# A change to a kernel

A Trainium2 kernel in raw Bass. Each change is traced through the code before it is run; then its result is given, and at the end why.

## The inputs

From the reference program:

~~~python
kernel_name = 'mk_decoder_preln_d1_seqx_r8_6d1da4'
~~~

The reference program's inputs, by name, type and shape:

~~~text
x: float32 [4, 512, 128]
ctx_1024: float32 [4, 77, 128]
mask_BxS2_ik0: int32 [4, 77]
L0_attn_Wq: float32 [128, 128]
L0_attn_bq: float32 [128]
L0_attn_Wk: float32 [128, 128]
L0_attn_bk: float32 [128]
L0_attn_Wv: float32 [128, 128]
L0_attn_bv: float32 [128]
L0_attn_Wo: float32 [128, 128]
L0_attn_bo: float32 [128]
L0_xattn_Wq: float32 [128, 128]
L0_xattn_bq: float32 [128]
L0_xattn_Wk: float32 [128, 128]
L0_xattn_bk: float32 [128]
L0_xattn_Wv: float32 [128, 128]
L0_xattn_bv: float32 [128]
L0_ffn_gate_weight: float32 [8, 128]
L0_ffn_w_gate: float32 [8, 64, 128]
L0_ffn_w_up: float32 [8, 64, 128]
L0_ffn_w_down: float32 [8, 128, 64]
L0_ffn_ws_gate: float32 [128, 128]
L0_ffn_ws_up: float32 [128, 128]
L0_ffn_ws_down: float32 [128, 128]
~~~

## The kernel

This version passes the check below. Parts that the changes do not touch are left out, as marked.

~~~python
import struct
from contextlib import ExitStack
import concourse.bass as bass
from concourse import mybir
ALU = mybir.AluOpType
ACT = mybir.ActivationFunctionType
AX_X = mybir.AxisListType.X
F32 = mybir.dt.float32
BF16 = mybir.dt.bfloat16
I32 = mybir.dt.int32
U32 = mybir.dt.uint32
P = 128
B = 4
N = 512
NT = N // P
H = 16
DK = P // H
NK = 77
E = 8
FC = 5
NPART = 3
QK = NPART * NPART * DK
ROWX = 96
# ... lines 24 to 26 left out
KSX = ROWX + 2 * NPART
SCALE = float(DK) ** -0.5
EPS = 1e-5
ROUTE = 2.5
TWO_ONES = struct.unpack("f", struct.pack("I", 0x3F803F80))[0]
START = 1
FAR = -1e30
MAX_TILES = [(qt, g, k) for qt, k in enumerate((4, 2, 1, 1)) for g in range(0, 4, k)]
# ... lines 35 to 40 left out
GROUPS = [(half, e) for half in range(2) for e in range(2)]
# ... lines 42 to 48 left out
TPG = len(PIECES)
TILES = TPG * len(GROUPS)
POOL_TILES = (0, 3, 5, 8)
def heads(half, e):
    return slice(8 * half + e, 8 * half + 8, 2)
def head(half, e, g):
    return 8 * half + 2 * g + e
# ... lines 56 to 68 left out
def max_uses(b, grp, last=False):
# ... lines 70 to 73 left out
CT, KV, AT, OUT_PROJ, XNT, XQ, XMAX, XSCORE = 1, 2, 4, 5, 6, 7, 8, 20
# ... lines 75 to 78 left out
def c_uses(b, u):
    return (0 if first(b) else (C_USES // 2 + FC) * b - FC) + u // 2 + pairs_before(b, u)
def c_written(b, u):
    return (0 if first(b) else (C_USES + 2 * FC) * b - 2 * FC) + u + 2 * pairs_before(b, u) + 1
def between(b, c):
    return 0 if isinstance(b, int) and b == B - 1 else BETWEEN[c]
def e_uses(b, c, k):
    return (C_USES // 2 + FC) * (b + 1) - FC + (between(b, c) + 1 - k) // 2 + c
def e_written(b, c, k):
    return (C_USES + 2 * FC) * (b + 1) - 2 * FC + between(b, c) + 2 * c + k + 1
# ... lines 89 to 106 left out
def batches(engine, slot):
    def body(b, last=False):
# ... lines 109 to 117 left out
    body(B - 1, last=True)
    for i in range(HEAD, SLOTS):
        slot(i, c=B - 1)
# ... lines 121 to 128 stand in the diff
    with ctx:
        def sb(name, shape, dt=F32):
            return ctx.enter_context(nc.sbuf_tensor(name, shape, dt))
        def sem(name):
            s = ctx.enter_context(nc.semaphore(name))
            counted.append(s)
            return s
# ... lines 136 to 139 left out
        mask_scr = nc.dram_tensor("mask_scr", (NPART, B, P), BF16, kind="Internal").ap()
        mx_scr = nc.dram_tensor("mx_scr", (NPART * 4, N), BF16, kind="Internal").ap()
        mxx_scr = nc.dram_tensor("mxx_scr", (NPART * H, N), BF16, kind="Internal").ap()
        kx_scr = nc.dram_tensor("kx_scr", (2 * NPART - 1, P, NK), BF16, kind="Internal").ap()
        w_sb = sb("w_sb", [P, 7, P])
# ... lines 145 to 157 stand in the diff
        sel_b = sb("sel_b", [P, 4, P], BF16)
        iota_sb = sb("iota_sb", [P, E])
# ... lines 160 to 162 left out
        mask_i = sb("mask_i", [B, NK], I32)
        mask_s = sb("mask_s", [B, 2, P])
        mask_b = sb("mask_b", [B, NPART, P], BF16)
# ... lines 166 to 171 left out
        xn = sb("xn", [P, NT, P])
# ... lines 173 to 177 left out
        Qs = sb("Qs", [P, H, N], BF16)
        Ks = sb("Ks", [P, H, N], BF16)
        Vs = sb("Vs", [P, NT, H, 32])
# ... lines 181 to 183 left out
        mx_part = sb("mx_part", [P, NT, P // 4, 4], BF16)
        mxT = sb("mxT", [NPART * 4, N], BF16)
        Ps = sb("Ps", [P, TPG, N])
        Nh = sb("Nh", [P, 2, N])
        den = sb("den", [P, NT * 4, 2])
        at = sb("at", [P, NT, P])
        atT = sb("atT", [P, N])
        x1 = sb("x1", [P, NT, P])
        cin = sb("cin", [NK, P])
        cT = sb("cT", [P, NK])
        kx_f = sb("kx_f", [P, NK])
        kx_r = sb("kx_r", [P, NK])
        kx_part = sb("kx_part", [P, NPART, NK], BF16)
        Kx = sb("Kx", [P, H, P], BF16)
        Vx = sb("Vx", [P, H, 32])
# ... lines 199 to 202 left out
        xn2 = sb("xn2", [P, NT, P])
# ... lines 204 to 207 left out
        Qx = sb("Qx", [P, H, N], BF16)
        mxx = sb("mxx", [P, NT, H])
        mxx_r = sb("mxx_r", [P, NT, H])
        mxx_part = sb("mxx_part", [P, NT, P // H, H], BF16)
        mxxT = sb("mxxT", [NPART * H, N], BF16)
        Px = sb("Px", [P, 8, N])
        Nx = sb("Nx", [P, 2, N])
# ... lines 215 to 227 left out
        comb_part = sb("comb_part", [P, NT, P // E, E], BF16)
        combT = sb("combT", [P, N], BF16)
        xe = sb("xe", [P, NT, P])
# ... lines 231 to 233 left out
        hm = sb("hm", [P, FC, N])
        yo = sb("yo", [P, NT, P])
        bank = [ctx.enter_context(nc.psum_tensor(f"bank{i}", [P, N], F32)) for i in range(8)]
        sc_bank = bank[0:2]
        mx_bank = bank[2:4]
# ... lines 239 to 249 stand in the diff
        s_ln = sem("s_ln")
        s_rstd = sem("s_rstd")
# ... lines 252 to 274 left out
        c_ready = sem("c_ready")
# ... lines 276 to 294 left out
        with nc.Block() as start:
            @start.sync
# ... lines 297 to 327 stand in the diff
                sp.wait_ge(s_split, START + 6 * b + 6)
                sp.dma_start(q_scr.rearrange("i r t -> r i t"), q_part[:, :, :]).then_inc(scr_out, 16)
# ... lines 330 to 332 left out
            def stacks_in(b, half):
                if not first(b):
                    sp.wait_ge(sc_ready, START + TILES * b - TILES // 2 * (1 - half))
                sp.wait_ge(scr_out, START + 48 * b + 48)
                for s in range(NPART):
                    row = DK * NPART * s
                    for stack, scr, at in ((Qs, q_scr, 0), (Ks, k_scr, DK * s)):
                        sp.dma_start(stack[row:row + DK * NPART, 8 * half:8 * half + 8, :],
                                     stack_rows(scr)[at:at + DK * NPART, 8 * half:8 * half + 8, :])\
                          .then_inc(stack_in[half], 16)
            def s_max_rows(b, grp, last):
# ... lines 344 to 346 left out
                sp.dma_start(Qs[ROWX:ROWX + NPART, heads(*GROUPS[grp]), :],
                             mx_scr.rearrange("(i h) t -> i h t", h=4)).then_inc(max_row, 16)
            def load_ctx(b):
                if not first(b):
                    sp.wait_ge(c_ready, START + c_written(b - 1, XMAX))
                sp.dma_start(cin[:, :], ctx_in[b]).then_inc(ctx_in_s, 16)
            def mask_row(b):
                sp.wait_ge(xpv_done, START + 4 * b)
                for i in reversed(range(NPART)):
                    sp.dma_start(Kx[ROWX + i:ROWX + i + 1, :, :],
                                 mask_scr[i:i + 1, bass.ds(b, 1), :].broadcast_to([1, H, P]))\
                      .then_inc(mask_rows, 16)
            def x_keys(b):
# ... lines 360 to 364 left out
                for s in range(NPART):
                    row = DK * NPART * s
                    sp.dma_start(Kx[row:row + DK * NPART, :, 0:NK],
                                 stack_rows(kx_scr)[DK * s:DK * (s + NPART)]).then_inc(xk_in, 16)
            def x_queries(b):
# ... lines 370 to 372 left out
                for s in range(NPART):
                    row = DK * NPART * s
                    sp.dma_start(Qx[row:row + DK * NPART, :, :], stack_rows(qx_scr)).then_inc(xq_in, 16)
# ... lines 376 to 385 stand in the diff
                        parts_out(s + 1)
                    if i == 10:
# ... lines 388 to 398 left out
                if s is not None and i % 3 == 1 and not (last and i == 10):
                    s_max_rows(s + (i == 10), (i // 3 + 1) % 4, last)
# ... lines 401 to 428 stand in the diff
                pool.wait_ge(s_rstd, START + 2 * b + 1)
                pool.tensor_tensor(rstd[:, :], ve[:, :], half_pow[:, :], ALU.pow).then_inc(s_rstd, 1)
            def s_bias(b):
# ... lines 432 to 434 left out
                pool.tensor_tensor(xb[:, :, :], xin[:, :, :], brow[:, 1:2, :].broadcast_to([P, NT, P]),
                                   ALU.add).then_inc(xb_done, 1)
            def s_values_in(b):
                pool.wait_ge(mb_free[1], START + front_uses(b) + 2)
                pool.wait_ge(pv_done, START + 12 * b)
                for e in range(2):
                    for t in range(NT):
                        v = v_sb[:, t].rearrange("p (g e d) -> p g e d", e=2, d=DK)[:, :, e, :]
                        bv = brow[:, 0].rearrange("p (g e d) -> p g e d", e=2, d=DK)[:, :, e, :]
                        last = pool.tensor_tensor(Vs[:, t, e:H:2, DK * e:DK * e + DK], v, bv, ALU.add)
# ... lines 445 to 450 left out
            def decay_tiles(b, s):
                for t in set_tiles(s):
                    if on_pool(t):
                        pool.wait_ge(exp_done, START + TILES * b + t + 1)
                        pool.tensor_tensor(Ps[:, t % TPG, :], Ps[:, t % TPG, :], dec[:, kind_of(t), :],
                                           ALU.mult).then_inc(dec_pool, 1)
            def slot(i, s=None, c=None, e=None, last=False):
# ... lines 458 to 463 left out
                if c is not None:
                    if i == 2:
                        x_norm_step(c, 0)
                    elif i == 11:
# ... lines 468 to 479 stand in the diff
                act.wait_ge(xb_done, START + b)
                act.wait_ge(s_ln, START + 3 * b)
                act.dma_start(xin[:, :, :], x_v[b]).then_inc(x_in, 16)
            def s_front(b):
                act.wait_ge(s_tr, START + b + 1)
                act.wait_ge(s_proj, START + 3 * b)
                copy(xnT[:, :], mx_bank[0][:, :], mb_free[0])
            def s_queries_keys(b):
                for i, part in ((0, q_part), (1, k_part)):
# ... lines 489 to 491 left out
                    ps = mx_bank[1 - i]
                    act.activation(qk_f[:, i, :], ps[:, :], ACT.Identity, bias=bcol[:, i:i + 1])
                    act.activation(part[:, 0, :], ps[:, :], ACT.Identity, bias=bcol[:, i:i + 1])\
                       .then_inc(mb_free[1 - i], 1)
            def s_max_row(b, grp):
                act.wait_ge(mx_tr, START + 4 * b + grp + 1)
                act.wait_ge(max_row, START + 128 * b + 32 * grp)
                copy(mxT[:, :], mx_bank[1][0:NPART * 4, 0:N // 2].bitcast(BF16), mb_free[1])
            def s_exp(b, i, t):
                act.wait_ge(sc_ready, START + TILES * b + t + 1)
                act.wait_ge(pv_done, START + (max(i - 2, 0) if first(b) else SLOTS * b + i - 2))
                act.activation(Ps[:, t % TPG, :], sc_bank[t % 2][:, :], ACT.Exp, scale=SCALE)\
                   .then_inc(exp_done, 1)
            def s_out(b, half):
                act.wait_ge(pv_done, START + SLOTS * b + 6 * half + 6)
                if not first(b):
                    act.wait_ge(c_ready, START + c_written(b - 1, XMAX))
                copy(Nh[:, half, :], s_bank[:, :], sb_free)
            def s_at(b):
                act.wait_ge(c_ready, START + c_written(b, AT))
                copy(atT[:, :], c_bank[AT % 2][:, :], c_free[AT % 2])
            def c_context(b):
                act.wait_ge(c_ready, START + c_written(b, CT))
                copy(cT[:, :], c_bank[CT % 2][:, 0:NK], c_free[CT % 2])
            def c_keys(b):
                act.wait_ge(c_ready, START + c_written(b, KV))
                act.wait_ge(xscr_out, START + 48 * b)
                act.activation(kx_f[:, :], c_bank[KV % 2][:, 0:NK], ACT.Identity, bias=bcol[:, 3:4])
                act.activation(kx_part[:, 0, :], c_bank[KV % 2][:, 0:NK], ACT.Identity, bias=bcol[:, 3:4])\
                   .then_inc(kx_ready, 1)
            def c_norm(b):
                act.wait_ge(c_ready, START + c_written(b, XNT))
                copy(xn2T[:, :], c_bank[XNT % 2][:, :], c_free[XNT % 2])
            def c_queries(b):
                act.wait_ge(c_ready, START + c_written(b, XQ))
                act.activation(qx_f[:, :], c_bank[XQ % 2][:, :], ACT.Identity, bias=bcol[:, 2:3])
                act.activation(qx_part[:, 0, :], c_bank[XQ % 2][:, :], ACT.Identity, bias=bcol[:, 2:3])\
                   .then_inc(c_free[XQ % 2], 1)
            def c_max_row(b):
                act.wait_ge(xb_ready, START + 10 * b + 1)
                act.wait_ge(xmax_row, START + 32 * b)
                copy(mxxT[:, :], x_bank[0:NPART * H, 0:N // 2].bitcast(BF16), xb_free)
                act.wait_ge(xb_free, START + 8 * b + 1)
                act.dma_start(mxx_scr, mxxT[:, :]).then_inc(xmax_row, 16)
            def c_max_stack(b):
                act.wait_ge(xmax_row, START + 32 * b + 16)
                act.dma_start(Qx[ROWX + NPART:ROWX + 2 * NPART, :, :], mxx_scr.rearrange("(i h) t -> i h t", h=H))\
                   .then_inc(xmax_row, 16)
            def c_exp(b, t):
                u = XSCORE + t
                act.wait_ge(c_ready, START + c_written(b, u))
                act.wait_ge(xpv_done, START + 4 * b + max(t // 4 - 1, 0))
                act.activation(Px[:, t % 8, :], c_bank[u % 2][:, :], ACT.Exp, scale=SCALE)\
                   .then_inc(c_free[u % 2], 1)
            def c_out(b, half):
                act.wait_ge(xpv_done, START + 4 * b + 2 * half + 2)
                copy(Nx[:, half, :], x_bank[:, :], xb_free)
            def experts_in(b):
                act.wait_ge(xb_ready, START + 10 * b + 4)
                copy(xeT[:, :], x_bank[:, :], xb_free)
            def logits(b):
                act.wait_ge(xb_ready, START + 10 * b + 5)
                act.activation(eg[:, :, :], x_bank[:, 0:NT * E].rearrange("p (t e) -> p t e", e=E),
                               ACT.Exp, scale=-1.0).then_inc(xb_free, 1)
            def expert(b, c):
                act.wait_ge(c_ready, START + e_written(b, c, 0))
                act.activation(th[:, :], c_bank[0][:, :], ACT.Tanh, scale=0.5).then_inc(tanh_done, 1)
            def weights(b):
                act.wait_ge(xb_ready, START + 10 * b + 6)
                copy(combT[0:NPART * E, :], x_bank[0:NPART * E, 0:N // 2].bitcast(BF16), xb_free)
            def slot(i, s=None, c=None, e=None, last=False):
                for j in range(STEPS):
# ... lines 564 to 600 left out
                    if e is not None:
# ... lines 602 to 610 left out
                        elif at == (2, 2):
                            expert(e, 2)
                        elif at == (2, 3):
# ... lines 614 to 647 stand in the diff
                for t in range(NT):
                    last = dve.bn_stats(st[:, t, :], src[:, t, :])
                last.then_inc(steps, 1)
# ... lines 651 to 655 left out
            def norm_apply(src, m, r, dst, steps, at, scale_sem, scale_at):
                dve.wait_ge(steps, START + at + 2)
                dve.wait_ge(scale_sem, START + scale_at)
                for t in range(NT):
                    last = dve.tensor_scalar(dst[:, t, :], src[:, t, :], m[:, t, 0:1], r[:, t:t + 1],
                                             ALU.subtract, ALU.mult)
# ... lines 662 to 665 left out
            def s_apply(b):
                dve.wait_ge(s_tr, START + b)
                norm_apply(xin, mv, rstd, xn, s_ln, 3 * b, s_rstd, 2 * b + 2)
            def s_front(b):
                n = front_uses(b)
                dve.wait_ge(scr_out, START + 48 * b)
                for i, part in ((0, q_part), (1, k_part)):
                    dve.wait_ge(mb_free[1 - i], START + n + 1 + i)
                    dve.tensor_tensor(qk_r[:, i, :], qk_f[:, i, :], part[:, 0, :], ALU.subtract)\
                       .then_inc(s_split, 1)
                for i, part in ((0, q_part), (1, k_part)):
                    dve.wait_ge(s_split, START + 6 * b + 1 + i)
                    dve.tensor_copy(part[:, 1, :], qk_r[:, i, :]).then_inc(s_split, 1)
                for i, part in ((0, q_part), (1, k_part)):
                    dve.wait_ge(s_split, START + 6 * b + 3 + i)
                    dve.tensor_tensor(part[:, 2, :], qk_r[:, i, :], part[:, 1, :], ALU.subtract)\
                       .then_inc(s_split, 1)
            def s_value_rows(b):
                dve.wait_ge(s_proj, START + 3 * b + 3)
                dve.wait_ge(v_in, START + b)
                dve.tensor_copy(v_sb[:, :, :], mx_bank[1][:, :].rearrange("p (t d) -> p t d", d=P))\
                   .then_inc(mb_free[1], 1)
            def s_max(b, grp, n, last):
# ... lines 689 to 694 left out
                dve.tensor_reduce(mx[:, qt, g:g + k],
                                  mx_bank[n % 2][:, 0:k * w].rearrange("p (h k) -> p h k", k=w),
                                  axis=AX_X, op=ALU.max, negate=True).then_inc(mb_free[n % 2], 1)
                if n == NM - 1:
# ... lines 699 to 701 left out
                    split(mx, mx_r, mx_part, mx_split, 16 * b + 4 * grp)
            def split(src, rest, part, steps, at):
                dve.tensor_copy(part[:, :, 0, :], src[:, :, :]).then_inc(steps, 1)
                dve.wait_ge(steps, START + at + 1)
                dve.tensor_tensor(rest[:, :, :], src[:, :, :], part[:, :, 0, :], ALU.subtract).then_inc(steps, 1)
                dve.wait_ge(steps, START + at + 2)
                dve.tensor_copy(part[:, :, 1, :], rest[:, :, :]).then_inc(steps, 1)
                dve.wait_ge(steps, START + at + 3)
                dve.tensor_tensor(part[:, :, 2, :], rest[:, :, :], part[:, :, 1, :], ALU.subtract)\
                   .then_inc(steps, 1)
            def s_decay(b, t):
                if not on_pool(t):
                    dve.wait_ge(exp_done, START + TILES * b + t + 1)
                    dve.tensor_tensor(Ps[:, t % TPG, :], Ps[:, t % TPG, :], dec[:, kind_of(t), :],
                                      ALU.mult).then_inc(dec_dve, 1)
            def normalise(b, half, ps, d, dst, ready, ready_at, steps, steps_at, free):
                v = ps[:, :].rearrange("p (u c) -> p u c", c=32)
# ... lines 719 to 722 left out
                for e in range(2):
                    to = dst[:, :, 64 * half:64 * half + 64].rearrange("p t (g c) -> p t g c", g=4)
                    last = dve.tensor_tensor(to[:, :, :, DK * e:DK * e + DK],
                                             v[:, :, DK * e:DK * e + DK].rearrange("p (t g) d -> p t g d", g=4),
                                             d[:, :, e:e + 1].rearrange("p (t g) o -> p t g o", g=4)
                                             .broadcast_to([P, NT, 4, DK]), ALU.mult)
                last.then_inc(free, 1)
            def s_tail(b, half):
                u = HALF[half]
                if half:
                    dve.wait_ge(c_free[HALF[0] % 2], START + c_uses(b, HALF[0]) + 1)
                normalise(b, half, c_bank[u % 2], den, at, c_ready, c_written(b, u), s_norm, 2 * b + half,
                          c_free[u % 2])
            def s_result(b):
                dve.wait_ge(c_ready, START + c_written(b, OUT_PROJ))
# ... lines 738 to 741 left out
            def c_keys(b):
# ... lines 743 to 749 left out
                dve.tensor_tensor(kx_r[:, :], kx_f[:, :], kx_part[:, 0, :], ALU.subtract).then_inc(x_split, 1)
# ... lines 751 to 760 left out
            def c_front(b):
                dve.wait_ge(c_free[XQ % 2], START + c_uses(b, XQ) + 1)
                dve.tensor_tensor(qx_r[:, :], qx_f[:, :], qx_part[:, 0, :], ALU.subtract).then_inc(x_split, 1)
# ... lines 764 to 768 left out
            def c_max(b, n):
                qt, h, k = XMAX_TILES[n]
                u = XMAX + n
                dve.wait_ge(c_ready, START + c_written(b, u))
# ... lines 773 to 807 left out
            def routing_weights(b):
# ... lines 809 to 813 left out
                dve.scalar_tensor_tensor(topw[:, :, :], top[:, :, 0:2], ROUTE, wsum[:, :, :].broadcast_to([P, NT, 2]),
                                         ALU.mult, ALU.mult).then_inc(g_step, 1)
                dve.wait_ge(g_step, START + at + 6)
                for k in range(2):
                    for t in range(NT):
                        last = dve.tensor_scalar(comb[:, k, t, :], iota_sb[:, :], topf[:, t, k:k + 1],
                                                 topw[:, t, k:k + 1], ALU.is_equal, ALU.mult)
# ... lines 821 to 823 left out
            def routing_split(b):
                at = 12 * b
                dve.wait_ge(g_step, START + at + 8)
                split(comb_f, comb_r, comb_part, g_step, at + 8)
            def expert(b, c):
                dve.wait_ge(tanh_done, START + FC * b + c + 1)
                dve.scalar_tensor_tensor(ga[:, :], th[:, :], 1.0, c_bank[0][:, :],
                                         ALU.add, ALU.mult).then_inc(c_free[0], 1)
                dve.wait_ge(c_ready, START + e_written(b, c, 1))
                dve.wait_ge(c_free[0], START + e_uses(b, c, 0) + 1)
                dve.scalar_tensor_tensor(hm[:, c, :], ga[:, :], 0.5, c_bank[1][:, :],
                                         ALU.mult, ALU.mult).then_inc(c_free[1], 1)
            def expert_weight(b, c):
                if c < FC - 1:
                    dve.wait_ge(xb_ready, START + 10 * b + 7 + c)
                    dve.wait_ge(c_free[1], START + e_uses(b, c, 1) + 1)
                    dve.tensor_tensor(hm[:, c, :], hm[:, c, :], x_bank[:, :], ALU.mult)\
                       .then_inc(gate_done, 1)
            def result(b):
                dve.wait_ge(down_done, START + b + 1)
                dve.wait_ge(y_out, START + 16 * b)
                dve.tensor_tensor(yo[:, :, :], x_bank[:, :].rearrange("p (t d) -> p t d", d=P), x2[:, :, :],
                                  ALU.add).then_inc(y_ready, 1)
            def slot(i, s=None, c=None, e=None, last=False):
                for j in range(STEPS):
# ... lines 849 to 868 left out
                    if c is not None:
# ... lines 870 to 890 left out
                        elif at == (11, 3):
                            norm_apply(x2, mvx, rstdx, xe, x_ln, 6 * c + 3, x_rstd, 4 * c + 4)
                    if e is not None:
# ... lines 894 to 911 left out
                            expert_weight(e, 3)
                        elif at == (3, 1):
# ... lines 914 to 927 stand in the diff
            def mm(dst, lhsT, rhs, start=True, stop=True):
                return pe.matmul(dst, lhsT, rhs, start=start, stop=stop, skip_group_check=True)
            def s_front(b):
                n = front_uses(b)
# ... lines 932 to 938 stand in the diff
                pe.wait_ge(mb_free[0], START + n + 1)
                pe.wait_ge(mb_free[1], START + n)
                mm(mx_bank[1][:, :], w_sb[:, WQ, :], xnT[:, :]).then_inc(s_proj, 1)
                mm(mx_bank[0][:, :], w_sb[:, WK, :], xnT[:, :]).then_inc(s_proj, 1)
                pe.wait_ge(mb_free[1], START + n + 1)
                for t in range(NT):
                    last = mm(mx_bank[1][:, P * t:P * t + P], xnT[:, P * t:P * t + P], w_sb[:, WV, :])
                last.then_inc(s_proj, 1)
            def s_max(b, grp, n, last):
                half, e = GROUPS[grp]
                qt, g0, k = MAX_TILES[n]
                w = P * (qt + 1)
                if n == 0:
                    pe.wait_ge(stack_in[half], START + 96 * b + 96)
                pe.wait_ge(mb_free[n % 2], START + max_uses(b, grp, last) + n // 2)
                for i in range(k):
                    h = head(half, e, g0 + i)
                    mm(mx_bank[n % 2][:, w * i:w * i + w], Qs[0:KM, h, P * qt:P * qt + P],
                       Ks[0:KM, h, 0:w], stop=False)
                    ins = mm(mx_bank[n % 2][:, w * i + w - P:w * i + w], id_b[:, :], diag_b[:, :],
                             start=False)
                ins.then_inc(max_ready, 1)
            def s_max_turn(b, grp, last):
                pe.wait_ge(mx_split, START + 16 * b + 4 * grp + 4)
                pe.wait_ge(mb_free[1], START + max_uses(b, grp, last) + NM // 2)
                for t in range(NT):
                    ins = pe.transpose(mx_bank[1][:, P // 2 * t:P // 2 * (t + 1)].bitcast(BF16),
                                       mx_part[:, t].rearrange("p i h -> p (i h)"), id_b[:, :])
                ins.then_inc(mx_tr, 1)
            def s_scores(b, t):
                half, e = GROUPS[t // TPG]
# ... lines 970 to 975 left out
                for g, kt, c in PIECES[t % TPG]:
                    h = head(half, e, g)
                    w = N - P * kt
                    last = mm(sc_bank[t % 2][:, c:c + w], Ks[0:KS, h, P * kt:P * kt + P],
                              Qs[0:KS, h, P * kt:N])
                last.then_inc(sc_ready, 1)
            def s_values(b, s):
                half, e = GROUPS[s // 3]
# ... lines 984 to 990 left out
                for i, g, kt, c in sorted(pieces, key=lambda p: (p[2], p[1])):
                    h = head(half, e, g)
                    w = N - P * kt
                    last = mm(s_bank[32 * g:32 * g + 32, P * kt:N], Vs[:, kt, h, :], Ps[:, i, c:c + w],
# ... lines 995 to 998 left out
                return c_bank[u % 2]
            def s_tail(b, half):
# ... lines 1001 to 1013 stand in the diff
                ps = c_use(b, OUT_PROJ)
                for t in range(NT):
                    last = mm(ps[:, P * t:P * t + P], atT[:, P * t:P * t + P], w_sb[:, WO, :])
                last.then_inc(c_ready, 1)
# ... lines 1018 to 1024 stand in the diff
                mm(ps[:, 0:NK], w_sb[:, WXK, :], cT[:, :])
                mm(ps[0:NK, P:2 * P], cT[:, :], w_sb[:, WXV, :]).then_inc(c_ready, 1)
            def c_norm(b):
# ... lines 1028 to 1034 stand in the diff
                ps = c_use(b, XQ)
                mm(ps[:, :], w_sb[:, WXQ, :], xn2T[:, :]).then_inc(c_ready, 1)
            def c_max(b, n):
# ... lines 1038 to 1042 left out
                ps = c_use(b, XMAX + n)
                for i in range(k):
                    last = mm(ps[:, NK * i:NK * i + NK], Qx[0:KMX, h0 + i, P * qt:P * qt + P],
                              Kx[0:KMX, h0 + i, 0:NK])
                last.then_inc(c_ready, 1)
            def c_max_turn(b):
                pe.wait_ge(xmx_split, START + 4 * b + 4)
                pe.wait_ge(y_ready, START + b)
                for t in range(NT):
                    last = pe.transpose(x_bank[:, P // 2 * t:P // 2 * (t + 1)].bitcast(BF16),
                                        mxx_part[:, t].rearrange("p i h -> p (i h)"), id_b[:, :])
                last.then_inc(xb_ready, 1)
            def c_score(b, t):
# ... lines 1056 to 1058 left out
                ps = c_use(b, XSCORE + t)
                mm(ps[:, :], Kx[0:KSX, h, :], Qx[0:KSX, h, :]).then_inc(c_ready, 1)
            def c_values(b, v):
# ... lines 1062 to 1065 left out
                for g in range(4):
                    last = mm(x_bank[32 * g:32 * g + 32, :], Vx[:, head(v // 2, v % 2, g), :],
                              Px[:, 4 * (v % 2) + g, :], start=v % 2 == 0, stop=v % 2 == 1)
                last.then_inc(xpv_done, 1)
# ... lines 1070 to 1082 stand in the diff
                for t in range(NT):
# ... lines 1084 to 1090 stand in the diff
                pe.wait_ge(g_step, START + 12 * b + 12)
                pe.wait_ge(xb_free, START + 8 * b + 7)
                for t in range(NT):
                    last = pe.transpose(x_bank[:, P // 2 * t:P // 2 * (t + 1)].bitcast(BF16),
                                        comb_part[:, t].rearrange("p i e -> p (i e)"), id_b[:, :])
                last.then_inc(xb_ready, 1)
            def expert_weight(b, c):
# ... lines 1098 to 1101 left out
                mm(x_bank[:, :], sel_b[:, c, :], combT[:, :]).then_inc(xb_ready, 1)
            def experts_out(b):
                pe.wait_ge(gate_done, START + 4 * b + 4)
                pe.wait_ge(c_free[1], START + e_uses(b, FC - 1, 1) + 1)
                for t in range(NT):
                    for c in range(FC):
# ... lines 1108 to 1117 stand in the diff
                    if s is not None:
                        for t in s_tiles(i, j):
                            s_scores(s, t)
# ... lines 1121 to 1164 left out
                    if e is not None:
# ... lines 1166 to 1182 left out
                        elif at == (3, 0):
                            expert_weight(e, 3)
# ... lines 1185 to 1197 stand in the diff
    import concourse.bacc as bacc
    from concourse.bass_utils import run_bass_kernel_spmd as run
# ... lines 1200 to 1205 stand in the diff
    def by_dim(w):
# ... lines 1207 to 1223 stand in the diff
    arrays = {k: np.ascontiguousarray(v) for k, v in arrays.items()}
    nc = bacc.Bacc("TRN2", target_bir_lowering=False, num_devices=1)
    args = {k: nc.dram_tensor(k, v.shape, mybir.dt.from_np(v.dtype), kind="ExternalInput").ap()
            for k, v in arrays.items()}
    out = nc.dram_tensor("out", (B, N, P), F32, kind="ExternalOutput").ap()
    decoder_layer(nc, out=out, **args)
    return run(nc, [arrays], core_ids=[0]).results[0]["out"]
~~~

## The check

Each version is built for the chip and then run in the instruction-level simulator with its race detector on. The run must end, and the outputs must be finite and agree with the reference within bounds. A version can fail by a data race, a semaphore race, a deadlock, NaN or inf, wrong values, a read of memory that it has not written, or a refusal by the build. The simulator fills memory that was never written with NaN and refuses most reads of bytes that still belong to an earlier tile. The race detector takes semaphore waits and drains, with what follows from them, as order. Queue order serves between TensorE's matmuls and transposes, except in the row-tile case below; on another engine it does not order a compute instruction's write after an earlier compute instruction's read, whatever the distance. It also counts as data races, when nothing orders them, two engines on one PSUM bank and 32-partition quadrant, reads included; two matmuls from different row tiles of one tiling mode into one bank and quadrant; and two Pool instructions in which different Q7 cores both read or both write the same 16 partitions, the cores being counted from each operand's start partition. A wait on an engine's compute instruction covers its earlier compute instructions. Most reads of SBUF or PSUM bytes last written under another tensor's name are refused, padding included.

## Change 1, to the kernel above

~~~diff
--- before.py
+++ after.py
@@ -121,8 +121,8 @@
     for i in range(HEAD):
         slot(i, e=B - 1)
 POOL_N, DVE_N = applied_before(TILES - 1, True), applied_before(TILES - 1, False)
-def decoder_layer(nc, x, ctx_in, mask, wq, wk, wv, wo, wxq, wxk, wxv, bias_cols, bias_rows,
-                  wg, wu, wd, gate, ident, diag, decay, sel, iota, out):
+def decoder_layer(nc, x, ctx_in, mask, w, bias_cols, bias_rows, wgu, wd, gate, squares, decay, sel, iota,
+                  out):
     x_v = x.rearrange("b (t p) d -> b p t d", p=P)
     out_v = out.rearrange("b (t p) d -> b p t d", p=P)
     ctx = ExitStack()
@@ -145,13 +145,13 @@
         WQ, WK, WV, WO, WXQ, WXK, WXV = range(7)
         bcol = sb("bcol", [P, 4])
         brow = sb("brow", [P, 3, P])
-        wg_sb = sb("wg_sb", [P, FC * P])
-        wu_sb = sb("wu_sb", [P, FC * P])
+        wgu_sb = sb("wgu_sb", [P, 2, FC * P])
         wd_sb = sb("wd_sb", [P, FC, P])
         gate_sb = sb("gate_sb", [P, E])
-        id_f = sb("id_f", [P, P])
+        sq_f = sb("sq_f", [P, 2, P])
+        id_f = sq_f[:, 0, :]
+        diag_f = sq_f[:, 1, :]
         id_b = sb("id_b", [P, P], BF16)
-        diag_f = sb("diag_f", [P, P])
         diag_b = sb("diag_b", [P, P], BF16)
         dec = sb("dec", [P, 3, N])
         sel_f = sb("sel_f", [P, 4, P])
@@ -239,11 +239,12 @@
         s_bank = bank[4]
         c_bank = bank[5:7]
         x_bank = bank[7]
+        first_in = sem("first_in")
+        mask_in = sem("mask_in")
         w_in = sem("w_in")
-        mask_in = sem("mask_in")
-        set_up = sem("set_up")
         mask_ready = sem("mask_ready")
         mask_out = sem("mask_out")
+        set_up = sem("set_up")
         preset = sem("preset")
         counted.clear()
         x_in = sem("x_in")
@@ -297,31 +298,25 @@
             def _(sp):
                 for s in counted:
                     sp.sem_inc(s, START)
-        N_W = 7 + 4 + 3 + 11
+        N_FIRST, N_W = 4, 8
         block = ctx.enter_context(nc.Block())
         @block.sync
         def _(sp):
             sp.dma_start(xin[:, :, :], x_v[0]).then_inc(x_in, 16)
+            w_v = w.rearrange("n i o -> i n o")
+            sp.dma_start(sq_f[:, :, :], squares.rearrange("n i o -> i n o")).then_inc(first_in, 16)
+            sp.dma_start(w_sb[:, WQ:WO, :], w_v[:, WQ:WO, :]).then_inc(first_in, 16)
+            sp.dma_start(bcol[:, :], bias_cols).then_inc(first_in, 16)
+            sp.dma_start(brow[:, :, :], bias_rows.partition_broadcast(P)).then_inc(first_in, 16)
             sp.dma_start(mask_i[:, :], mask).then_inc(mask_in, 16)
-            for i, w in enumerate((wq, wk, wv, wo, wxq, wxk, wxv)):
-                sp.dma_start(w_sb[:, i, :], w).then_inc(w_in, 16)
-            for i in range(4):
-                sp.dma_start(bcol[:, i:i + 1], bias_cols[i].rearrange("(d o) -> d o", o=1)).then_inc(w_in, 16)
-            for i in range(3):
-                sp.dma_start(brow[:, i, :], bias_rows[i].partition_broadcast(P)).then_inc(w_in, 16)
-            sp.dma_start(id_f[:, :], ident).then_inc(w_in, 16)
-            sp.dma_start(diag_f[:, :], diag).then_inc(w_in, 16)
-            sp.dma_start(dec[:, 0, :], decay).then_inc(w_in, 16)
-            sp.dma_start(dec[:, 1, 0:384], decay[:, 0:384]).then_inc(w_in, 16)
-            sp.dma_start(dec[:, 1, 384:512], decay[:, 0:128]).then_inc(w_in, 16)
-            sp.dma_start(dec[:, 2, 0:256], decay[:, 0:256]).then_inc(w_in, 16)
-            sp.dma_start(dec[:, 2, 256:512], decay[:, 0:256]).then_inc(w_in, 16)
+            sp.dma_start(dec[:, :, :], decay).then_inc(w_in, 16)
+            sp.dma_start(w_sb[:, WO:, :], w_v[:, WO:, :]).then_inc(w_in, 16)
             sp.dma_start(sel_f[:, :, :], sel).then_inc(w_in, 16)
             sp.dma_start(iota_sb[:, :], iota).then_inc(w_in, 16)
             sp.dma_start(gate_sb[:, :], gate).then_inc(w_in, 16)
             sp.dma_start(wd_sb[:, :, :], wd.rearrange("c f h -> f c h")).then_inc(w_in, 16)
-            sp.dma_start(wg_sb[:, :], wg).then_inc(mask_in, 16)
-            sp.dma_start(wu_sb[:, :], wu).then_inc(mask_in, 16)
+            for i in range(2):
+                sp.dma_start(wgu_sb[:, i, :], wgu[i]).then_inc(w_in, 16)
             def stack_rows(scr):
                 return scr.rearrange("i (d h) t -> (i d) h t", h=H)
             def parts_out(b):
@@ -376,10 +371,6 @@
             def store_y(b):
                 sp.wait_ge(y_ready, START + b + 1)
                 sp.dma_start(out_v[b], yo[:, :, :]).then_inc(y_out, 16)
-            sp.wait_ge(preset, 1)
-            sp.wait_ge(mask_ready, 6)
-            sp.dma_start(mask_scr.rearrange("i b k -> b i k"), mask_b[:, :, :]).then_inc(mask_out, 16)
-            sp.wait_ge(mask_out, 16)
             def slot(i, s=None, c=None, e=None, last=False):
                 if s is not None:
                     if not last and i == 6:
@@ -401,28 +392,23 @@
                 if e is not None and i == HEAD - 1:
                     store_y(e)
             parts_out(0)
+            sp.wait_ge(preset, 2)
+            sp.wait_ge(set_up, 1)
             stacks_in(0, 0)
             stacks_in(0, 1)
             s_max_rows(0, 0, False)
+            sp.wait_ge(preset, 6)
+            sp.wait_ge(mask_ready, 6)
+            sp.dma_start(mask_scr.rearrange("i b k -> b i k"), mask_b[:, :, :]).then_inc(mask_out, 16)
+            sp.wait_ge(mask_out, 16)
             batches(sp, slot)
             sp.wait_ge(y_out, START + 16 * B)
         @block.gpsimd
         def _(pool):
-            for stack in (Qs, Ks, Qx, Kx):
-                pool.memset(stack[0:ROWX, :, :].bitcast(F32), 0.0)
-            pool.memset(Vs[:, :, :, :], 0.0)
-            pool.memset(Vx[:, :, :], 0.0)
-            pool.memset(combT[:, :], 0.0)
-            for part in (mx_part, mxx_part, comb_part):
-                pool.memset(part[:, :, :, :], 0.0)
             pool.memset(eps_sb[:, :], EPS)
             pool.memset(half_pow[:, :], -0.5).then_inc(preset, 1)
-            pool.wait_ge(preset, 1)
-            for e in range(2):
-                pool.memset(Vs[:, :, e:H:2, 16 + 8 * e:24 + 8 * e], 1.0)
-                pool.memset(Vx[:, e:H:2, 16 + 8 * e:24 + 8 * e], 1.0).then_inc(preset, 1)
-            pool.wait_ge(w_in, 16 * N_W)
-            pool.wait_ge(preset, 3)
+            def zero_rows(stack):
+                return pool.memset(stack[0:ROWX, :, :].bitcast(F32), 0.0)
             def s_norm_step(b):
                 pool.wait_ge(s_ln, START + 3 * b + 2)
                 pool.tensor_tensor(ve[:, :], mv[:, :, 1], eps_sb[:, :], ALU.add).then_inc(s_rstd, 1)
@@ -468,12 +454,32 @@
                         x_norm_step(c, 1)
                 if s is not None and i == 2:
                     s_bias(s)
+            pool.wait_ge(preset, 1)
             s_norm_step(0)
+            zero_rows(Qs).then_inc(preset, 1)
+            pool.memset(Vs[:, :, :, :], 0.0)
+            pool.memset(mx_part[:, :, :, :], 0.0).then_inc(preset, 1)
+            pool.wait_ge(preset, 3)
+            for e in range(2):
+                last = pool.memset(Vs[:, :, e:H:2, 16 + 8 * e:24 + 8 * e], 1.0)
+            last.then_inc(preset, 1)
+            pool.wait_ge(first_in, 16 * N_FIRST)
+            pool.wait_ge(preset, 4)
             s_values_in(0)
+            zero_rows(Qx)
+            zero_rows(Kx)
+            pool.memset(combT[:, :], 0.0)
+            for part in (mxx_part, comb_part):
+                pool.memset(part[:, :, :, :], 0.0)
+            pool.memset(Vx[:, :, :], 0.0).then_inc(preset, 1)
+            pool.wait_ge(preset, 5)
+            for e in range(2):
+                last = pool.memset(Vx[:, e:H:2, 16 + 8 * e:24 + 8 * e], 1.0)
+            last.then_inc(preset, 1)
+            pool.wait_ge(w_in, 16 * N_W)
             batches(pool, slot)
         @block.scalar
         def _(act):
-            act.wait_ge(w_in, 16 * N_W)
             def copy(dst, src, signal):
                 act.activation(dst, src, ACT.Copy).then_inc(signal, 1)
             def load_x(b):
@@ -614,34 +620,14 @@
                             expert(e, 3)
                         elif at == (3, 0):
                             expert(e, 4)
+            act.wait_ge(first_in, 16 * N_FIRST)
             s_front(0)
             s_queries_keys(0)
             s_max_row(0, 0)
+            act.wait_ge(preset, 6)
             batches(act, slot)
         @block.vector
         def _(dve):
-            for stack in (Ks, Qx, Kx):
-                dve.memset(stack[ROWX:P, :, :].bitcast(F32), TWO_ONES)
-            dve.memset(mask_s[:, 0, :], FAR).then_inc(mask_ready, 1)
-            dve.wait_ge(mask_in, 48)
-            dve.wait_ge(mask_ready, 1)
-            dve.tensor_scalar(mask_s[:, 0, 0:NK], mask_i[:, :], 1.0, 10000.0 / SCALE,
-                              ALU.subtract, ALU.mult).then_inc(mask_ready, 1)
-            dve.wait_ge(mask_ready, 2)
-            dve.tensor_copy(mask_b[:, 0, :], mask_s[:, 0, :]).then_inc(mask_ready, 1)
-            dve.wait_ge(mask_ready, 3)
-            dve.tensor_tensor(mask_s[:, 1, :], mask_s[:, 0, :], mask_b[:, 0, :], ALU.subtract)\
-               .then_inc(mask_ready, 1)
-            dve.wait_ge(mask_ready, 4)
-            dve.tensor_copy(mask_b[:, 1, :], mask_s[:, 1, :]).then_inc(mask_ready, 1)
-            dve.wait_ge(mask_ready, 5)
-            dve.tensor_tensor(mask_b[:, 2, :], mask_s[:, 1, :], mask_b[:, 1, :], ALU.subtract)\
-               .then_inc(mask_ready, 1)
-            dve.wait_ge(w_in, 16 * N_W)
-            dve.wait_ge(preset, 3)
-            dve.tensor_copy(id_b[:, :], id_f[:, :])
-            dve.tensor_copy(diag_b[:, :], diag_f[:, :])
-            dve.tensor_copy(sel_b[:, :, :], sel_f[:, :, :]).then_inc(set_up, 1)
             def carry(i):
                 dve.memset(spare[0:1, i:i + 1], 0.0)
             def norm_stats(src, st, m, steps, at):
@@ -914,14 +900,40 @@
                             expert(e, 4)
                         elif at == (3, 3):
                             result(e)
+            dve.memset(Ks[0:ROWX, :, :].bitcast(F32), 0.0).then_inc(set_up, 1)
             s_stats(0)
             s_apply(0)
+            dve.wait_ge(first_in, 16 * N_FIRST)
+            dve.tensor_copy(id_b[:, :], id_f)
+            dve.tensor_copy(diag_b[:, :], diag_f).then_inc(set_up, 1)
             s_front(0)
             s_value_rows(0)
+            dve.memset(Ks[ROWX:P, :, :].bitcast(F32), TWO_ONES).then_inc(set_up, 1)
+            for stack in (Qx, Kx):
+                dve.memset(stack[ROWX:P, :, :].bitcast(F32), TWO_ONES)
+            dve.memset(mask_s[:, 0, :], FAR).then_inc(mask_ready, 1)
+            dve.wait_ge(preset, 4)
             for n in range(NM):
                 s_max(0, 0, n, False)
             for n in range(AHEAD):
                 s_max(0, 1, n, False)
+            dve.wait_ge(mask_in, 16)
+            dve.wait_ge(mask_ready, 1)
+            dve.tensor_scalar(mask_s[:, 0, 0:NK], mask_i[:, :], 1.0, 10000.0 / SCALE,
+                              ALU.subtract, ALU.mult).then_inc(mask_ready, 1)
+            dve.wait_ge(mask_ready, 2)
+            dve.tensor_copy(mask_b[:, 0, :], mask_s[:, 0, :]).then_inc(mask_ready, 1)
+            dve.wait_ge(mask_ready, 3)
+            dve.tensor_tensor(mask_s[:, 1, :], mask_s[:, 0, :], mask_b[:, 0, :], ALU.subtract)\
+               .then_inc(mask_ready, 1)
+            dve.wait_ge(mask_ready, 4)
+            dve.tensor_copy(mask_b[:, 1, :], mask_s[:, 1, :]).then_inc(mask_ready, 1)
+            dve.wait_ge(mask_ready, 5)
+            dve.tensor_tensor(mask_b[:, 2, :], mask_s[:, 1, :], mask_b[:, 1, :], ALU.subtract)\
+               .then_inc(mask_ready, 1)
+            dve.wait_ge(w_in, 16 * N_W)
+            dve.wait_ge(preset, 6)
+            dve.tensor_copy(sel_b[:, :, :], sel_f[:, :, :]).then_inc(set_up, 1)
             batches(dve, slot)
         @block.tensor
         def _(pe):
@@ -932,7 +944,7 @@
                 pe.wait_ge(s_ln, START + 3 * b + 3)
                 pe.wait_ge(mb_free[0], START + n)
                 for t in range(NT):
-                    last = pe.transpose(mx_bank[0][:, P * t:P * t + P], xn[:, t, :], id_f[:, :])
+                    last = pe.transpose(mx_bank[0][:, P * t:P * t + P], xn[:, t, :], id_f)
                 last.then_inc(s_tr, 1)
             def s_project(b):
                 n = front_uses(b)
@@ -1001,13 +1013,13 @@
                 pe.wait_ge(sb_free, START + 2 * b + 1 + half)
                 ps = c_use(b, HALF[half])
                 for t in range(NT):
-                    last = pe.transpose(ps[:, P * t:P * t + P], Nh[:, half, P * t:P * t + P], id_f[:, :])
+                    last = pe.transpose(ps[:, P * t:P * t + P], Nh[:, half, P * t:P * t + P], id_f)
                 last.then_inc(c_ready, 1)
             def s_at(b):
                 pe.wait_ge(c_free[HALF[1] % 2], START + c_uses(b, HALF[1]) + 1)
                 ps = c_use(b, AT)
                 for t in range(NT):
-                    last = pe.transpose(ps[:, P * t:P * t + P], at[:, t, :], id_f[:, :])
+                    last = pe.transpose(ps[:, P * t:P * t + P], at[:, t, :], id_f)
                 last.then_inc(c_ready, 1)
             def s_out_proj(b):
                 pe.wait_ge(c_free[AT % 2], START + c_uses(b, AT) + 1)
@@ -1018,7 +1030,7 @@
             def c_context(b):
                 ps = c_use(b, CT)
                 pe.wait_ge(ctx_in_s, START + 16 * b + 16)
-                pe.transpose(ps[:, 0:NK], cin[:, :], id_f[0:NK, 0:NK]).then_inc(c_ready, 1)
+                pe.transpose(ps[:, 0:NK], cin[:, :], sq_f[0:NK, 0, 0:NK]).then_inc(c_ready, 1)
             def c_keys(b):
                 pe.wait_ge(c_free[CT % 2], START + c_uses(b, CT) + 1)
                 ps = c_use(b, KV)
@@ -1028,7 +1040,7 @@
                 pe.wait_ge(x_ln, START + 6 * b + 3)
                 ps = c_use(b, XNT)
                 for t in range(NT):
-                    last = pe.transpose(ps[:, P * t:P * t + P], xn2[:, t, :], id_f[:, :])
+                    last = pe.transpose(ps[:, P * t:P * t + P], xn2[:, t, :], id_f)
                 last.then_inc(c_ready, 1)
             def c_queries(b):
                 pe.wait_ge(c_free[XNT % 2], START + c_uses(b, XNT) + 1)
@@ -1070,13 +1082,13 @@
             def c_tail(b, half):
                 pe.wait_ge(xb_free, START + 8 * b + 3 + half)
                 for t in range(NT):
-                    last = pe.transpose(x_bank[:, P * t:P * t + P], Nx[:, half, P * t:P * t + P], id_f[:, :])
+                    last = pe.transpose(x_bank[:, P * t:P * t + P], Nx[:, half, P * t:P * t + P], id_f)
                 last.then_inc(xb_ready, 1)
             def experts_in(b):
                 pe.wait_ge(x_ln, START + 6 * b + 6)
                 pe.wait_ge(xb_free, START + 8 * b + 5)
                 for t in range(NT):
-                    last = pe.transpose(x_bank[:, P * t:P * t + P], xe[:, t, :], id_f[:, :])
+                    last = pe.transpose(x_bank[:, P * t:P * t + P], xe[:, t, :], id_f)
                 last.then_inc(xb_ready, 1)
             def logits(b):
                 pe.wait_ge(xb_free, START + 8 * b + 6)
@@ -1084,7 +1096,7 @@
                     last = mm(x_bank[:, E * t:E * t + E], xeT[:, P * t:P * t + P], gate_sb[:, :])
                 last.then_inc(xb_ready, 1)
             def expert(b, c):
-                for k, w in enumerate((wg_sb, wu_sb)):
+                for k, w in enumerate((wgu_sb[:, 0], wgu_sb[:, 1])):
                     pe.wait_ge(c_free[k], START + e_uses(b, c, k))
                     mm(c_bank[k][:, :], w[:, P * c:P * c + P], xeT[:, :]).then_inc(c_ready, 1)
             def weights(b):
@@ -1108,10 +1120,6 @@
                         last = mm(x_bank[:, P * t:P * t + P], hm[:, c, P * t:P * t + P], wd_sb[:, c, :],
                                   start=c == 0, stop=c == FC - 1)
                 last.then_inc(down_done, 1)
-            pe.wait_ge(w_in, 16 * N_W)
-            pe.wait_ge(mask_in, 48)
-            pe.wait_ge(preset, 3)
-            pe.wait_ge(set_up, 1)
             def slot(i, s=None, c=None, e=None, last=False):
                 for j in range(STEPS):
                     at = (i, j)
@@ -1185,13 +1193,18 @@
                             expert(e, 4)
                         elif at == (3, 2):
                             experts_out(e)
+            pe.wait_ge(first_in, 16 * N_FIRST)
             s_front(0)
             s_project(0)
+            pe.wait_ge(set_up, 2)
             for n in range(NM):
                 s_max(0, 0, n, False)
             s_max_turn(0, 0, False)
             for n in range(AHEAD):
                 s_max(0, 1, n, False)
+            pe.wait_ge(w_in, 16 * N_W)
+            pe.wait_ge(preset, 6)
+            pe.wait_ge(set_up, 4)
             batches(pe, slot)
 def kernel(**inputs):
     import numpy as np
@@ -1200,6 +1213,7 @@
     a = {k: np.ascontiguousarray(v) for k, v in inputs.items()}
     i, j = np.arange(P)[:, None], np.arange(P)[None, :]
     delta = np.arange(N)[None, :] - np.arange(P)[:, None]
+    decay = np.where(delta < 0, 0.0, np.maximum(delta, 1).astype(np.float64) ** -0.25).astype(np.float32)
     part_expert = np.arange(P)[:, None, None]
     column_expert = 2 * np.arange(4)[None, :, None] + np.arange(P)[None, None, :] // 64
     ffn = "L0_ffn_"
@@ -1207,17 +1221,17 @@
         return w.reshape(*w.shape[:-1], H, DK).swapaxes(-1, -2).reshape(w.shape)
     arrays = {
         "x": a["x"], "ctx_in": a["ctx_1024"], "mask": a["mask_BxS2_ik0"],
-        "wq": by_dim(a["L0_attn_Wq"]), "wk": by_dim(a["L0_attn_Wk"]), "wv": a["L0_attn_Wv"], "wo": a["L0_attn_Wo"],
-        "wxq": by_dim(a["L0_xattn_Wq"].T), "wxk": by_dim(a["L0_xattn_Wk"].T), "wxv": a["L0_xattn_Wv"].T,
-        "bias_cols": by_dim(np.stack([a["L0_attn_bq"], a["L0_attn_bk"], a["L0_xattn_bq"], a["L0_xattn_bk"]])),
+        "w": np.stack([by_dim(a["L0_attn_Wq"]), by_dim(a["L0_attn_Wk"]), a["L0_attn_Wv"], a["L0_attn_Wo"],
+                       by_dim(a["L0_xattn_Wq"].T), by_dim(a["L0_xattn_Wk"].T), a["L0_xattn_Wv"].T]),
+        "bias_cols": by_dim(np.stack([a["L0_attn_bq"], a["L0_attn_bk"], a["L0_xattn_bq"], a["L0_xattn_bk"]])).T,
         "bias_rows": np.stack([a["L0_attn_bv"], a["L0_attn_bo"], a["L0_xattn_bv"]]),
-        "wg": np.concatenate([a[ffn + "w_gate"].reshape(512, P), a[ffn + "ws_gate"]]).T,
-        "wu": np.concatenate([a[ffn + "w_up"].reshape(512, P), a[ffn + "ws_up"]]).T,
+        "wgu": np.stack([np.concatenate([a[ffn + "w_" + k].reshape(512, P), a[ffn + "ws_" + k]]).T
+                         for k in ("gate", "up")]),
         "wd": np.concatenate([a[ffn + "w_down"].transpose(0, 2, 1).reshape(4, P, P), a[ffn + "ws_down"].T[None]]),
         "gate": a[ffn + "gate_weight"].T,
-        "ident": np.eye(P, dtype=np.float32),
-        "diag": np.where(j > i, np.float32(FAR), np.float32(0)).astype(np.float32),
-        "decay": np.where(delta < 0, 0.0, np.maximum(delta, 1).astype(np.float64) ** -0.25).astype(np.float32),
+        "squares": np.stack([np.eye(P), np.where(j > i, FAR, 0.0)]).astype(np.float32),
+        "decay": np.stack([decay, np.concatenate([decay[:, :384], decay[:, :128]], 1),
+                           np.concatenate([decay[:, :256], decay[:, :256]], 1)], 1),
         "sel": np.where(part_expert < NPART * E, part_expert % E == column_expert, False).astype(np.float32),
         "iota": np.tile(np.arange(E, dtype=np.float32), (P, 1)),
     }
~~~

### Trace

1. The hunks, in order.
   - Signature: seven weights become `w`, gate and up become `wgu`, and ident and diag become `squares`.
   - SBUF: `wgu_sb` replaces `wg_sb` and `wu_sb`; `sq_f` replaces two tensors, with `id_f` and `diag_f` as views.
   - Semaphores: `first_in` is new, and `mask_in` and `set_up` move, all before `counted.clear()`.
   - SP: loads are regrouped under `first_in` and `w_in`, and the mask store moves after `s_max_rows(0, 0, False)`.
   - Pool: memsets are reordered into six `preset` steps, with `Ks` removed.
   - ACT: waits on `first_in`, and later on `preset` 6.
   - DVE: zeroes `Ks`, and its setup and mask chain are spread through the prologue in four `set_up` steps.
   - PE: the up-front waits are split, and the identity operands become views.
   - Host: arrays are stacked to match.

2. Load counts. `first_in` is raised by `sq_f`, `w_sb[:, WQ:WO, :]`, `bcol` and `brow`, which is 4 × 16 = 64, and `N_FIRST` is 4. `w_in` is raised by `dec`, `w_sb[:, WO:, :]`, `sel_f`, `iota_sb`, `gate_sb`, `wd_sb` and two `wgu_sb` loads, which is 8, and `N_W` is 8. Only the mask load raises `mask_in`, and DVE waits for 16. Each wait takes the full sum, so no partial count can stand in for a landed load, which is the danger the Trainium skill's DMA page describes.

3. Shapes. `w` is [7, P, P]; its rearranged slice 0:3 has the shape of `w_sb[:, 0:3, :]`, and 3:7 fills the rest. `bias_cols` is [P, 4] after `.T` and is made contiguous. `bias_rows` broadcasts to [P, 3, P]. `decay` is stacked on axis 1 to [P, 3, N]; kind 1 is 384 + 128 columns and kind 2 is 256 + 256, as the removed loads built them. `squares` is [2, P, P] with FAR where j > i. `wgu[i]` is [P, 640], equal to `FC * P`. The weight order matches `range(7)`, transposes included. In the printed SP body nothing assigns `w`, so it remains the parameter.

4. Views. `id_f` is a [P, P] slice over dim 0 of `sq_f`; the transposes take it whole, and `c_context` takes `sq_f[0:NK, 0, 0:NK]`. In `expert`, `wgu_sb[:, 0]` is sliced again by column. Partitions stay in dim 0 throughout, so these operands are legal.

5. Pool `preset` values: `half_pow` 1, `zero_rows(Qs)` 2, `mx_part` 3, Vs ones 4, Vx zeros 5, Vx ones 6. Does a ones memset overlap unfinished zeros? `pool.wait_ge(preset, 3)` covers the Vs zeros before it, and `pool.wait_ge(preset, 5)` covers Vx. `s_values_in(0)` writes columns 0:16, while the ones take 16:32; the zeros are behind `preset` 4. `s_norm_step(0)` reads `eps_sb` and `half_pow` after `preset` 1. `brow` is behind `first_in`. All Pool operands here start at partition 0, so one core keeps one set of 16 partitions.

6. Is `Ks` zeroed before the stacks land? DVE's first instruction is `dve.memset(Ks[0:ROWX, :, :].bitcast(F32), 0.0).then_inc(set_up, 1)`. SP runs `sp.wait_ge(preset, 2)` and `sp.wait_ge(set_up, 1)` ahead of `stacks_in(0, 0)`. Both zeroings therefore precede the DMAs into rows 0:72. PE's `s_max` waits `set_up` 2 and `stack_in`, so rows 72:96 are written as well. The value of `KM` is on a left-out line; rows of `Qs` from 96 are filled only by `s_max_rows`, after the first maxima, which the earlier version also did, so a `KM` above 96 would have read unwritten rows there too.

7. `Ks[ROWX:P]` gets ones at `set_up` 3. `s_scores` reads `Ks[0:KS]` only inside `batches`, behind PE's `set_up` 4. The partitions are disjoint from the stack DMAs.

8. `Qx` and `Kx`. Pool zeroes rows 0:96 by `preset` 5; DVE sets rows 96:128 before `mask_s`'s memset raises `mask_ready` to 1. SP's `x_keys`, `x_queries` and `mask_row` run in `batches`, after `preset` 6 and `mask_ready` 6, which cover both. ACT's `c_max_stack` writes `Qx[99:102]` by DMA: its chain goes through `xb_ready` from PE, and PE has passed `set_up` 4, so DVE's memset is behind it.

9. Padding buffers. `mx_part` is zeroed by `preset` 3, and DVE waits 4 before the first `split`; PE's transpose follows `mx_split`. `mxx_part` and `comb_part` are behind DVE's `preset` 6. `combT` is written by ACT in `weights`, after `act.wait_ge(preset, 6)`, and PE also holds 6.

10. Waits removed from ACT: `w_in`. Its constants are only `bcol`, under `first_in`. Pool reads `dec` in `batches` after its `w_in`; DVE reads `dec`, `sel_f` and `iota_sb` after its own. PE's `s_front` and `s_project` use `id_f`, WQ, WK and WV, which are the `first_in` slices; WO, `gate_sb`, `wd_sb` and `wgu_sb` come after `w_in`. `id_b` and `diag_b` precede `s_max` by `set_up` 2, which the second copy raises.

11. Can the prologue lock? DVE stats feed Pool's `s_norm_step`, then `s_apply`, PE's transposes, ACT's copy and the projections. DVE's `s_front` feeds SP's `parts_out(0)`. Pool's `s_values_in` wants DVE's `s_value_rows`, which DVE runs before waiting `preset` 4; Pool raised 4 ahead of `s_values_in`. SP's stacks need only `preset` 2 and `set_up` 1, both earlier.
    PE's maxima release DVE; `s_max_turn` follows `split`; ACT's `s_max_row` frees bank 1 for the `AHEAD` uses. Only then does DVE start the mask chain, and SP's wait for `mask_ready` 6 stands after the `s_max_rows` store. Pool reaches 6 without SP's later work. No cycle appears.

12. Mask chain: `mask_s` memset is 1, then 2 to 6 with a wait before each consumer. The store follows 6, and `mask_out` 16 precedes `mask_row`. This closes.

13. Forecast: no fault follows from the printed lines. The riskiest new access is the stack DMA into `Qs` and `Ks`, now zeroed by two engines; `sp.wait_ge(preset, 2)` with `sp.wait_ge(set_up, 1)` closes it. The left-out bodies are untouched. A pass is expected.

Verdict before the run: it passes the check (chance of passing: 89 in 100).

### Result

The version passed the check.

## Why change 1 passed

A near version failed with a data race:

~~~text
RaceCondition: Serialization hazard (Pool instruction with Q7 core 4 writing SBUF partitions 64-79 then Pool instruction with Q7 core 0 writing SBUF partitions 64-79): the earlier instruction is Pool instruction #9 and engine Pool is only synchronized with Pool instructions through #8 when the current instruction issues; two Q7 cores both reading, or both writing, the same 16 SBUF partitions at the same time can corrupt data and hang the Pool engine (seen on trn2 hardware). Make the Pool engine wait for the earlier instruction's completion before it issues the current one.
Earlier instruction:
[cut]
~~~

From that version to this one:

~~~diff
--- before.py
+++ after.py
@@ -409,5 +409,5 @@
             pool.memset(half_pow[:, :], -0.5).then_inc(preset, 1)
             def zero_rows(stack):
-                return pool.memset(stack[64:ROWX, :, :].bitcast(F32), 0.0)
+                return pool.memset(stack[0:ROWX, :, :].bitcast(F32), 0.0)
             def s_norm_step(b):
                 pool.wait_ge(s_ln, START + 3 * b + 2)
@@ -901,5 +901,5 @@
                         elif at == (3, 3):
                             result(e)
-            dve.memset(Ks[64:ROWX, :, :].bitcast(F32), 0.0).then_inc(set_up, 1)
+            dve.memset(Ks[0:ROWX, :, :].bitcast(F32), 0.0).then_inc(set_up, 1)
             s_stats(0)
             s_apply(0)
~~~

The easiest place to break is the reordered Pool setup. There `zero_rows` runs between full-height operations with few waits. In the passing version it reads `pool.memset(stack[0:ROWX, :, :].bitcast(F32), 0.0)`. The start partition is 0, as for its printed neighbours, so core 4 owns partitions 64-79 in every one and no two cores share a set.

The near version wrote `stack[64:ROWX, :, :]`. Cores are counted from the operand's start partition, so core 0 then writes 64-79. That is the second half of the message: "Q7 core 4 writing SBUF partitions 64-79 then Pool instruction with Q7 core 0". The rule comes from the check and the message. The Trainium skill's GPSIMD page adds that consecutive Pool instructions are no barrier between cores.

The message does not name the pair. It is likely the `ALU.pow` that writes `rstd`, followed by `zero_rows(Qs)`: the wait on `s_rstd` before the pow covers the `ve` add, and no wait follows the pow. The later `zero_rows(Qx)` after `s_values_in(0)` has the same shape as far as its lines are printed. The near version stopped at its first error, so whether its other lines were sound is not run.

The zeroing of rows 0:96 of `Qs` and `Ks` must also precede the stack DMAs into rows 0:72. `sp.wait_ge(preset, 2)` and `sp.wait_ge(set_up, 1)` hold that.

On a chip. No chip run of this version is shown, and a pass in the simulator leaves that open.

The trace in hindsight. Step 5 decided it: "All Pool operands here start at partition 0, so one core keeps one set of 16 partitions" is exactly what the near version broke. Step 13 ranked the stack DMA as riskiest instead; that access is real and its closing waits are right.

Step 11 is false in "SP's stacks need only `preset` 2 and `set_up` 1": `stacks_in` also runs `sp.wait_ge(scr_out, START + 48 * b + 48)`, which is START + 48 for batch 0. The finding of no cycle stands, since `parts_out(0)` is issued earlier on SP. Its "Only then does DVE start the mask chain" is inexact too: the `mask_s` memset that raises `mask_ready` to 1 stands before the maxima, and only the steps from 2 to 6 stand after them.

Step 6 left `KM` open, and steps 8, 10 and 11 rested partly on left-out bodies. The passing run settles for the simulator that no unwritten read and no deadlock occurs there.

To carry over. When Pool setup memsets are reordered or narrowed, compare the start partition of each Pool operand with its unwaited neighbours: a start of 64 beside a full-height operand with a start of 0 gives two Q7 cores the same 16 partitions, which counts as a race when both read or both write them.
